# A change to a kernel

A Trainium2 kernel in raw Bass. Each change is traced through the code before it is run; then its result is given, and at the end why.

## The inputs

The reference program's inputs, by name, type and shape:

~~~text
dense_ctx: float32 [512, 16]
ids: int32 [512, 64]
tbl_0: float32 [12500, 16]
tbl_1: float32 [1000, 16]
tbl_2: float32 [1000, 16]
tbl_3: float32 [125000, 16]
tbl_4: float32 [12500, 16]
tbl_5: float32 [1250, 16]
tbl_6: float32 [12500, 16]
tbl_7: float32 [125000, 16]
tbl_8: float32 [1000, 16]
tbl_9: float32 [1250, 16]
tbl_10: float32 [125000, 16]
tbl_11: float32 [12500, 16]
tbl_12: float32 [1250, 16]
tbl_13: float32 [125000, 16]
tbl_14: float32 [1250, 16]
tbl_15: float32 [1000, 16]
tbl_16: float32 [1250, 16]
tbl_17: float32 [1250, 16]
tbl_18: float32 [12500, 16]
tbl_19: float32 [1000, 16]
tbl_20: float32 [12500, 16]
tbl_21: float32 [12500, 16]
tbl_22: float32 [12500, 16]
tbl_23: float32 [125000, 16]
tbl_24: float32 [1250, 16]
tbl_25: float32 [12500, 16]
tbl_26: float32 [125000, 16]
tbl_27: float32 [1000, 16]
tbl_28: float32 [1250, 16]
tbl_29: float32 [1000, 16]
tbl_30: float32 [125000, 16]
tbl_31: float32 [1250, 16]
tbl_32: float32 [125000, 16]
tbl_33: float32 [12500, 16]
tbl_34: float32 [125000, 16]
tbl_35: float32 [1000, 16]
tbl_36: float32 [1250, 16]
tbl_37: float32 [1000, 16]
tbl_38: float32 [12500, 16]
tbl_39: float32 [12500, 16]
tbl_40: float32 [1250, 16]
tbl_41: float32 [125000, 16]
tbl_42: float32 [125000, 16]
tbl_43: float32 [12500, 16]
tbl_44: float32 [1250, 16]
tbl_45: float32 [1000, 16]
tbl_46: float32 [12500, 16]
tbl_47: float32 [125000, 16]
tbl_48: float32 [12500, 16]
tbl_49: float32 [1000, 16]
tbl_50: float32 [125000, 16]
tbl_51: float32 [12500, 16]
tbl_52: float32 [12500, 16]
tbl_53: float32 [1000, 16]
tbl_54: float32 [12500, 16]
tbl_55: float32 [1250, 16]
tbl_56: float32 [1000, 16]
tbl_57: float32 [1000, 16]
tbl_58: float32 [1000, 16]
tbl_59: float32 [1250, 16]
tbl_60: float32 [12500, 16]
tbl_61: float32 [1250, 16]
tbl_62: float32 [1250, 16]
tbl_63: float32 [1000, 16]
W_top1: float32 [400, 512]
b_top1: float32 [512]
W_top2: float32 [512, 256]
b_top2: float32 [256]
W_top3: float32 [256, 1]
L0_rec_W0: float32 [4096, 128]
L0_rec_W1: float32 [8192, 128]
L0_rec_W2: float32 [8192, 128]
~~~

## The kernel

This version passes the check below.

~~~python
from contextlib import ExitStack
import numpy as np
import concourse.bass as bass
from concourse import mybir
ALU = mybir.AluOpType
ACT = mybir.ActivationFunctionType
AX = mybir.AxisListType
F32 = mybir.dt.float32
F32R = mybir.dt.float32r
I32 = mybir.dt.int32
P = 128
B = 512
F = 64
D = 16
N = 128
COLS = 512
SAMPLES = COLS // D
GROUPS = B // SAMPLES
TILES = COLS // P
TS = P // D
BLOCK = 4
BLOCKS = GROUPS // BLOCK
H1, H2 = 512, 256
QUAD = 4
QUADS = F // QUAD
SLOTS = TILES * QUADS
YBANKS = 4
ROTA = 5
ROTB = 4
TILES0 = [(kb, a) for kb in range(ROTB) for a in range(ROTA if kb == 0 else ROTA - 1)]
NT0 = len(TILES0)
ZBUFS = 3
ZHBUFS = 2
SPLIT = range(1, NT0, 2)
NSPLIT = len(SPLIT)
MIXED = [8]
DVE_QUADS = [q for q in range(QUADS) if q % 2 == 0]
ACT_QUADS = [q for q in range(QUADS) if q % 2 == 1 or q in MIXED]
POOL_QUADS = [q for q in range(QUADS) if q % 2 == 1][1:]
ND, NA, ADDS = len(DVE_QUADS), len(ACT_QUADS), len(POOL_QUADS)
TMPS = 3
FOLD_AFTER = {DVE_QUADS[1]: 0, DVE_QUADS[3]: 1, DVE_QUADS[4]: 2}
HIGH_SLOT = 5
LOW_SLOT = 10
XS3_SLOT = 4
XT_SLOT = 8
X_OUT_SLOT = 9
L0_SLOT = [18 + (n * 40) // (NT0 - 1) for n in range(NT0)]
Z_SLOT = [s - 8 for s in L0_SLOT]
ZHI_SLOT = [s - 6 for s in L0_SLOT]
ZLO_SLOT = [s - 4 for s in L0_SLOT]
COPY_SLOT = {2: 0, 3: 1, 4: 2}
HIGH0_SLOT = 59
LOW0_SLOT = 60
SUM_SLOT = 12
G_SLOT = 12
G_OUT_SLOT = 13
H_SLOT = 18
H_OUT_SLOT = 19
GX_USES = 2 + TILES
LEAD = 1
GX_END = GROUPS * GX_USES + BLOCKS - 2 + LEAD
def quads_before(quads, slot):
    return slot // QUADS * len(quads) + sum(q < slot % QUADS for q in quads)
AHEAD_D = LEAD - quads_before(DVE_QUADS, 1 - YBANKS)
AHEAD_A = LEAD - quads_before(ACT_QUADS, 1 - YBANKS)
def halves_done(k, quads):
    return k * (2 * TILES * ND) + 2 * (quads + AHEAD_D)
def act_done(k, quads):
    return k * (TILES * NA) + (quads + AHEAD_A)
def adds_done(k, adds):
    return k * (TILES * ADDS) + (adds + LEAD)
def folds_done(k, folds):
    return k * (3 * TILES) + (folds + LEAD)
def gx_count(k, block, uses):
    return k * GX_USES + block + (uses + LEAD)
def tmp_slot(t, a):
    return (t * (NA - 1) + a - 1) % TMPS
def in_loops(eng, group, phase):
    with eng.Fori(0, BLOCKS - 1, 1) as block:
        with eng.Fori(0, BLOCK, 1) as q:
            group(eng.snap(block * BLOCK + q), q, block, True)
        phase(block)
    last = BLOCKS - 1
    with eng.Fori(0, BLOCK - 1, 1) as q:
        group(eng.snap(q + last * BLOCK), q, last, True)
    group(GROUPS - 1, BLOCK - 1, last, False)
def dlrm(nc, tables, ids, id_base, mask, eye, w0a, w0b, w1, w2, dense, wt1, bt1, wt2, bt2, wt3, y):
    x_dram = nc.dram_tensor("x_scratch", (GROUPS, F, COLS), F32, kind="Internal").ap()
    with ExitStack() as ctx:
        def sb(name, shape, dt=F32):
            return ctx.enter_context(nc.sbuf_tensor(name, shape, dt))
        def psum(name, shape):
            return ctx.enter_context(nc.psum_tensor(name, shape, F32))
        def sem(name):
            return ctx.enter_context(nc.semaphore(name))
        h0sum = sb("h0sum", [P, B])
        h1sum = sb("h1sum", [P, SAMPLES + B])
        h2sum = sb("h2sum", [P, TS + B])
        ident = sb("ident", [P, P])
        rota = sb("rota", [P, ROTA, COLS])
        rotb = sb("rotb", [P, ROTB, COLS])
        w1_hi = sb("w1_hi", [P, F * N], F32R)
        w1_lo = sb("w1_lo", [P, F * N], F32R)
        w2_sb = sb("w2_sb", [P, F, N])
        w0 = sb("w0", [P, NT0 - NSPLIT, N])
        w0_hi = sb("w0_hi", [P, NSPLIT, N], F32R)
        w0_lo = sb("w0_lo", [P, NSPLIT, N], F32R)
        gbuf = sb("gbuf", [P, F, P + TS])
        base_sb = sb("base_sb", [P, D], I32)
        idx = sb("idx", [P, (GROUPS + 1) * D], I32)
        idx_now = sb("idx_now", [P, D], I32)
        raw = sb("raw", [P, D * D])
        xnext = sb("xnext", [P, TILES, F])
        xs = sb("xs", [P, TILES, F])
        mask_sb = sb("mask_sb", [P, TS])
        bd = sb("bd", [P, TS, F])
        z = sb("z", [P, ZBUFS, COLS])
        z_hi = sb("z_hi", [P, ZHBUFS, COLS], F32R)
        z_lo = sb("z_lo", [P, ZHBUFS, COLS], F32R)
        h0_hi = sb("h0_hi", [P, COLS], F32R)
        h0_lo = sb("h0_lo", [P, COLS], F32R)
        tmp = sb("tmp", [P, TMPS, QUAD * N])
        acc_d = sb("acc_d", [P, 2, QUAD * N])
        acc_p = sb("acc_p", [P, 2, QUAD * N])
        h1 = sb("h1", [P, TILES, N])
        yq = psum("yq", [P, YBANKS, QUAD * N])
        l0acc = psum("l0acc", [P, COLS])
        gx = psum("gx", [P, COLS])
        ids_in = sem("ids_in")
        idx_ready = sem("idx_ready")
        consts_in = sem("consts_in")
        w0_in = sem("w0_in")
        w0_summed = sem("w0_summed")
        w0_hi_ready = sem("w0_hi_ready")
        w0_ready = sem("w0_ready")
        w1_in = [sem("w1_in0"), sem("w1_in1")]
        w1_hi_ready = sem("w1_hi_ready")
        w1_lo_ready = sem("w1_lo_ready")
        w2_in = sem("w2_in")
        looked_up = sem("looked_up")
        idx_staged = sem("idx_staged")
        x_written = sem("x_written")
        xt_in = sem("xt_in")
        rotb_in = [sem(f"rotb_in{kb}") for kb in range(ROTB)]
        rota_in = [None] + [sem(f"rota_in{a}") for a in range(1, ROTA)]
        z_ready = sem("z_ready")
        z_used = sem("z_used")
        z_hi_ready = sem("z_hi_ready")
        z_lo_ready = sem("z_lo_ready")
        h0_hi_ready = sem("h0_hi_ready")
        h0_lo_ready = sem("h0_lo_ready")
        h0_summed = sem("h0_summed")
        xs_ready = sem("xs_ready")
        bd_ready = sem("bd_ready")
        y_ready = sem("y_ready")
        dve_half = sem("dve_half")
        act_quad = sem("act_quad")
        pool_add = sem("pool_add")
        fold = sem("fold")
        gx_ready = sem("gx_ready")
        gx_taken = sem("gx_taken")
        zeroed = sem("zeroed")
        first_x_out = sem("first_x_out")
        bd_zeroed = sem("bd_zeroed")
        weights_in = sem("weights_in")
        dense_turned = sem("dense_turned")
        dense_ready = sem("dense_ready")
        lin1 = sem("lin1")
        hid1_ready = sem("hid1_ready")
        lin2 = sem("lin2")
        hid2_ready = sem("hid2_ready")
        lin3 = sem("lin3")
        y_in_sbuf = sem("y_in_sbuf")
        y_out = sem("y_out")
        a_flat, b_flat = rota[:].rearrange("p a c -> p (a c)"), rotb[:].rearrange("p a c -> p (a c)")
        small = H1 + B + B // P * D
        wt1_sb = a_flat[:, 0:3 * H1].rearrange("p (k f) -> p k f", f=H1)
        wt2_sb = a_flat[:, 3 * H1:3 * H1 + H1 // P * H2].rearrange("p (k f) -> p k f", f=H2)
        wt1d_sb = b_flat[0:D, 0:H1]
        dense_t = b_flat[0:D, H1:H1 + B]
        dense_sb = b_flat[:, H1 + B:small].rearrange("p (b d) -> p b d", d=D)
        bt1_sb = b_flat[:, small:small + H1 // P]
        bt2_sb = b_flat[:, small + H1 // P:small + (H1 + H2) // P]
        wt3_sb = b_flat[:, small + (H1 + H2) // P:small + (H1 + 2 * H2) // P]
        hid1 = [acc_d[:, 0, :], acc_d[:, 1, :], acc_p[:, 0, :], acc_p[:, 1, :]]
        hid2 = [z[:, 0, :], z[:, 1, :]]
        y_sb = z[0:1, 2, :]
        lin2_bank = [gx, l0acc]
        w1_view = w1.rearrange("(i j) n -> j i n", j=P)
        w2_view = w2.rearrange("(i j) n -> j i n", j=P)
        start = gbuf[:].rearrange("p i b -> p (i b)")
        w0a_sb = start[:, 0:NT0 * N].rearrange("p (t n) -> p t n", n=N)
        w0b_sb = start[:, NT0 * N:2 * NT0 * N].rearrange("p (t n) -> p t n", n=N)
        ids_sb = start[:, 2 * NT0 * N:2 * NT0 * N + GROUPS * D].bitcast(I32)
        CH = F // 4
        stage = [w2_sb[:, 0:CH, :], w2_sb[:, CH:2 * CH, :]]
        block = ctx.enter_context(nc.Block())
        @block.sync
        def _(sp):
            for r in range(TILES):
                rows = slice(r * SAMPLES, (r + 1) * SAMPLES)
                sp.dma_start(ids_sb[rows, :].rearrange("s (g f) -> s g f", f=D),
                             ids[:, r * D:(r + 1) * D].rearrange("(g s) f -> s g f", s=SAMPLES)).then_inc(ids_in, 16)
            sp.dma_start(base_sb[:], id_base).then_inc(ids_in, 16)
            sp.dma_start(ident[:], eye).then_inc(consts_in, 16)
            sp.dma_start(mask_sb[:], mask).then_inc(consts_in, 16)
            sp.dma_start(w0a_sb, w0a).then_inc(w0_in, 16)
            sp.dma_start(w0b_sb, w0b).then_inc(w0_in, 16)
            for c in range(2):
                sp.dma_start(stage[c], w1_view[:, c * CH:(c + 1) * CH, :]).then_inc(w1_in[c], 16)
            def bring(g, z_done):
                sp.wait_ge(looked_up, g * (16 * D) + 16 * D)
                dst = x_dram[bass.ds(g, 1), :, :].rearrange("o (r f) (s d) -> (o r) s f d", f=D, d=D)
                for r in range(TILES):
                    sp.dma_start(dst[r], raw[r * SAMPLES:(r + 1) * SAMPLES, :].rearrange("s (f d) -> s f d", d=D)).then_inc(x_written, 16)
                sp.wait_ge(x_written, g * (16 * TILES) + 16 * TILES)
                if z_done is not None:
                    sp.wait_ge(z_ready, z_done)
                for h in range(2):
                    sp.dma_start(rota[h * F:(h + 1) * F, 0, :], x_dram[bass.ds(g, 1), :, :].rearrange("o f c -> (o f) c")).then_inc(xt_in, 16)
                sp.wait_ge(xt_in, g * 32 + 32)
                for kb in range(ROTB):
                    for h in range(2):
                        first = F - 2 * kb - (1 - h)
                        sp.dma_start(rotb[h * F:(h + 1) * F, kb, :], rota[first:first + F, 0, :]).then_inc(rotb_in[kb], 16)
                    for a in range(1, ROTA) if kb == 0 else ():
                        for h in range(2):
                            sp.dma_start(rota[h * F:(h + 1) * F, a, :], rota[8 * a:8 * a + F, 0, :]).then_inc(rota_in[a], 16)
            bring(0, None)
            bring(1, NT0 + LEAD)
            sp.wait_ge(w1_lo_ready, F // CH)
            sp.dma_start(w2_sb[:], w2_view).then_inc(w2_in, 16)
            with sp.Fori(1, GROUPS - 1, 1) as k:
                bring(k + 1, k * NT0 + (NT0 + LEAD))
            sp.wait_ge(z_ready, GROUPS * NT0 + LEAD)
            sp.dma_start(dense_sb, dense.rearrange("(b p) d -> p b d", p=P)).then_inc(weights_in, 16)
            sp.dma_start(wt1_sb, wt1[0:3 * P, :].rearrange("(k p) f -> p k f", p=P)).then_inc(weights_in, 16)
            sp.dma_start(wt1d_sb, wt1[3 * P:3 * P + D, :]).then_inc(weights_in, 16)
            sp.dma_start(wt2_sb, wt2.rearrange("(k p) f -> p k f", p=P)).then_inc(weights_in, 16)
            with nc.allow_non_contiguous_dma(reason="a few hundred words"):
                sp.dma_start(bt1_sb, bt1.rearrange("(k p) -> p k", p=P)).then_inc(weights_in, 16)
                sp.dma_start(bt2_sb, bt2.rearrange("(k p) -> p k", p=P)).then_inc(weights_in, 16)
                sp.dma_start(wt3_sb, wt3.rearrange("(k p) o -> p (k o)", p=P)).then_inc(weights_in, 16)
            sp.wait_ge(y_in_sbuf, 1)
            sp.dma_start(y.rearrange("b o -> o b"), y_sb).then_inc(y_out, 16)
            sp.wait_ge(y_out, 16)
        def lookups(first, last):
            for f in range(first, last):
                nc.gpsimd.indirect_dma_start(out=raw[:, f * D:(f + 1) * D], out_offset=None, in_=tables,
                                             in_offset=bass.IndirectOffsetOnAxis(ap=idx_now[:, f:f + 1], axis=0)).then_inc(looked_up, 16)
        @block.gpsimd
        def _(pool):
            def stage_idx(g):
                nc.gpsimd.tensor_copy(idx_now[:], idx[:, bass.ds(g * D, D)]).then_inc(idx_staged, 1)
                pool.wait_ge(idx_staged, g + 1)
            for s in (pool_add, bd_ready):
                nc.gpsimd.sem_inc(s, LEAD)
            nc.gpsimd.memset(idx[:, GROUPS * D:], 0)
            pool.wait_ge(ids_in, 16 * (TILES + 1))
            nc.gpsimd.tensor_tensor(idx[:, 0:GROUPS * D].rearrange("p (g f) -> p g f", f=D), ids_sb.rearrange("p (g f) -> p g f", f=D),
                                    base_sb[:].unsqueeze(1).to_broadcast([P, GROUPS, D]), ALU.add).then_inc(idx_ready, 1)
            pool.wait_ge(idx_ready, 1)
            stage_idx(0)
            lookups(0, D)
            nc.gpsimd.memset(bd[:], 0.0).then_inc(bd_zeroed, 1)
            pool.wait_ge(x_written, 16 * TILES)
            stage_idx(1)
            lookups(0, D)
            pool.wait_ge(bd_zeroed, 1)
            pool.wait_ge(zeroed, 3)
            pool.wait_ge(consts_in, 32)
            def group(k, q, block_, layer0):
                given = 0
                for t in range(TILES):
                    if layer0 and t == 0:
                        pool.wait_ge(x_written, k * (16 * TILES) + 2 * 16 * TILES)
                        stage_idx(k + 2)
                    for a, quad in enumerate(POOL_QUADS, 1):
                        scaled = ACT_QUADS.index(quad)
                        pool.wait_ge(act_quad, act_done(k, t * NA + scaled + 1))
                        if a > 1:
                            pool.wait_ge(pool_add, adds_done(k, t * ADDS + a - 1))
                        acc = acc_p[:, t % 2, :]
                        nc.gpsimd.tensor_tensor(acc, acc, tmp[:, tmp_slot(t, scaled), :], ALU.add).then_inc(pool_add, 1)
                        if a == ADDS:
                            pool.wait_ge(xs_ready, k * TILES + (t + 1 + LEAD))
                            pool.wait_ge(gx_ready, gx_count(k, block_, ([2, 4, 5, 6] if layer0 else [1, 3, 4, 5])[t]))
                            nc.gpsimd.tensor_tensor(bd[:], xs[:, t:t + 1, :].to_broadcast([P, TS, F]),
                                                    mask_sb[:].unsqueeze(2).to_broadcast([P, TS, F]), ALU.mult).then_inc(bd_ready, 1)
                        upto = min(D, -(-(t * ADDS + a) * D // ((TILES - 1) * ADDS)))
                        if layer0 and upto > given:
                            lookups(given, upto)
                            given = upto
            in_loops(pool, group, lambda block_: None)
            pool.wait_ge(looked_up, (GROUPS + 1) * 16 * D)
        @block.scalar
        def _(act):
            def copy(out, in_, done):
                nc.scalar.activation(out, in_, ACT.Copy).then_inc(done, 1)
            def high(g, part):
                cols = slice(0, 3 * P) if part == 0 else slice(3 * P, COLS)
                copy(h0_hi[:, cols], l0acc[:, cols], h0_hi_ready)
            def z_high(g, n):
                act.wait_ge(z_ready, g * NT0 + (n + 1 + LEAD))
                if not (isinstance(g, int) and g == 0 and n // 2 < ZHBUFS):
                    act.wait_ge(z_used, g * NT0 + max(0, n - 2 * ZHBUFS + 1))
                copy(z_hi[:, n // 2 % ZHBUFS, :], z[:, n % ZBUFS, :], z_hi_ready)
            def x_out(g, uses):
                act.wait_ge(gx_ready, uses)
                act.wait_ge(xs_ready, g * TILES + LEAD)
                copy(xnext[:], gx[:].rearrange("p (t h i) -> p t h i", h=2, i=F)[:, :, 0, :], gx_taken)
            for s in (gx_taken, h0_hi_ready, z_hi_ready):
                nc.scalar.sem_inc(s, LEAD)
            nc.scalar.sem_inc(act_quad, AHEAD_A)
            act.wait_ge(w0_summed, 4)
            copy(w0_hi[:], w0a_sb[:, 1:NT0:2, :], w0_hi_ready)
            for c in range(2):
                act.wait_ge(w1_in[c], 16)
                copy(w1_hi[:, c * CH * N:(c + 1) * CH * N], stage[c].rearrange("p i n -> p (i n)"), w1_hi_ready)
            for c in range(2, F // CH):
                act.wait_ge(w1_lo_ready, c - 1)
                act.dma_start(stage[c % 2], w1_view[:, c * CH:(c + 1) * CH, :]).then_inc(w1_in[c % 2], 16)
            for c in range(2, F // CH):
                act.wait_ge(w1_in[c % 2], 32)
                copy(w1_hi[:, c * CH * N:(c + 1) * CH * N], stage[c % 2].rearrange("p i n -> p (i n)"), w1_hi_ready)
            act.wait_ge(gx_ready, 1)
            copy(xnext[:], gx[:].rearrange("p (t h i) -> p t h i", h=2, i=F)[:, :, 0, :], first_x_out)
            for n in SPLIT:
                z_high(0, n)
            act.wait_ge(z_used, NT0)
            high(0, 0)
            def group(k, q, block_, layer0):
                uses = 0
                for s in range(SLOTS):
                    t, qd = s // QUADS, s % QUADS
                    if qd in ACT_QUADS:
                        a = ACT_QUADS.index(qd)
                        if a == 0:
                            act.wait_ge(xs_ready, k * TILES + (t + 1 + LEAD))
                            act.wait_ge(fold, folds_done(k, max(0, 3 * (t - 1) + 1)))
                            out = acc_p[:, t % 2, :]
                        else:
                            before = t * (NA - 1) + a - 1 - TMPS
                            if before < 0:
                                act.wait_ge(pool_add, adds_done(k, 0))
                                act.wait_ge(dve_half, halves_done(k, LEAD - AHEAD_D))
                            else:
                                tile, quad = before // (NA - 1), ACT_QUADS[before % (NA - 1) + 1]
                                if quad in MIXED:
                                    act.wait_ge(dve_half, halves_done(k, tile * ND + DVE_QUADS.index(quad) + 1))
                                else:
                                    act.wait_ge(pool_add, adds_done(k, tile * ADDS + POOL_QUADS.index(quad) + 1))
                            out = tmp[:, tmp_slot(t, a), :]
                        act.wait_ge(y_ready, k * SLOTS + (s + 1))
                        for m in range(QUAD):
                            i = qd * QUAD + m
                            ins = nc.scalar.activation(out[:, m * N:(m + 1) * N], yq[:, s % YBANKS, m * N:(m + 1) * N],
                                                       ACT.Copy, scale=xs[:, t, i:i + 1])
                        ins.then_inc(act_quad, 1)
                    if s == HIGH_SLOT:
                        act.wait_ge(h0_lo_ready, k * 2 + (1 + LEAD))
                        high(k, 1)
                    if layer0 and s == X_OUT_SLOT:
                        x_out(k + 1, gx_count(k, block_, 1))
                        uses += 1
                    if qd == G_OUT_SLOT:
                        uses += 1
                        act.wait_ge(gx_ready, gx_count(k, block_, uses))
                        copy(gbuf[:, :, bass.ds(q * (TILES * TS) + t * TS, TS)].rearrange("p i s -> p s i"),
                             gx[:].rearrange("p (s i) -> p s i", i=F), gx_taken)
                    if s == H_OUT_SLOT:
                        uses += 1
                        act.wait_ge(gx_ready, gx_count(k, block_, uses))
                        copy(h1sum[:, bass.ds(k * SAMPLES, SAMPLES)], gx[:, 0:SAMPLES], gx_taken)
                    for n in SPLIT if layer0 else ():
                        if s == ZHI_SLOT[n]:
                            z_high(k + 1, n)
                    if layer0 and s == HIGH0_SLOT:
                        act.wait_ge(z_used, k * NT0 + 2 * NT0)
                        act.wait_ge(y_ready, k * SLOTS + 3 * QUADS)
                        high(k + 1, 0)
            def phase(block_):
                act.wait_ge(gx_ready, gx_count(block_ * BLOCK + BLOCK, block_, 1))
                copy(h2sum[:, bass.ds(block_ * P, P)], gx[:, 0:P], gx_taken)
            in_loops(act, group, phase)
            act.wait_ge(dense_turned, 1)
            copy(dense_t, l0acc[0:D, :], dense_ready)
            act.wait_ge(gx_ready, GX_END + 1)
            copy(gbuf[:, :, P:].rearrange("p i s -> p s i"), gx[:].rearrange("p (s i) -> p s i", i=F), gx_taken)
            act.wait_ge(gx_ready, GX_END + 2)
            copy(h1sum[:, B:B + SAMPLES], gx[:, 0:SAMPLES], gx_taken)
            act.wait_ge(gx_ready, GX_END + 3)
            copy(h2sum[:, B - P:], gx[:, 0:P + TS], gx_taken)
            act.wait_ge(weights_in, 16 * 7)
            for m in range(H1 // P):
                act.wait_ge(lin1, m + 1)
                nc.scalar.activation(hid1[m], yq[:, m, :], ACT.Relu, bias=bt1_sb[:, m:m + 1]).then_inc(hid1_ready, 1)
            for m in range(H2 // P):
                act.wait_ge(lin2, m + 1)
                nc.scalar.activation(hid2[m], lin2_bank[m][:], ACT.Relu, bias=bt2_sb[:, m:m + 1]).then_inc(hid2_ready, 1)
        @block.vector
        def _(dve):
            def product(g, n):
                kb, a = TILES0[n]
                if a == 0:
                    dve.wait_ge(rotb_in[kb], g * 32 + 32)
                elif kb == 0:
                    dve.wait_ge(rota_in[a], g * 32 + 32)
                if not (isinstance(g, int) and g == 0 and n < ZBUFS):
                    dve.wait_ge(z_used, g * NT0 + max(0, n - ZBUFS + 1))
                nc.vector.tensor_tensor(z[:, n % ZBUFS, :], rotb[:, kb, :], rota[:, a, :], ALU.mult).then_inc(z_ready, 1)
            def z_low(g, n):
                dve.wait_ge(z_hi_ready, g * NSPLIT + (n // 2 + 1 + LEAD))
                half = n // 2 % ZHBUFS
                nc.vector.tensor_tensor(z_lo[:, half, :], z[:, n % ZBUFS, :], z_hi[:, half, :].bitcast(F32), ALU.subtract).then_inc(z_lo_ready, 1)
            def low(g, part):
                cols = slice(0, 3 * P) if part == 0 else slice(3 * P, COLS)
                dve.wait_ge(h0_hi_ready, g * 2 + (part + 1 + LEAD))
                nc.vector.tensor_tensor(h0_lo[:, cols], l0acc[:, cols], h0_hi[:, cols].bitcast(F32),
                                        ALU.subtract).then_inc(h0_lo_ready, 1)
            def sum_depths(g):
                nc.vector.tensor_reduce(h0sum[:, bass.ds(g * SAMPLES, SAMPLES)], l0acc[:].rearrange("p (s d) -> p s d", d=D),
                                        AX.X, ALU.add).then_inc(h0_summed, 1)
            def scalars(t):
                nc.vector.tensor_copy(xs[:, t, :], xnext[:, t, :]).then_inc(xs_ready, 1)
            for s in (h0_lo_ready, h0_summed, xs_ready, fold, z_ready, z_lo_ready):
                nc.vector.sem_inc(s, LEAD)
            nc.vector.memset(h1[:], 0.0).then_inc(zeroed, 1)
            nc.vector.memset(acc_d[:], 0.0).then_inc(zeroed, 1)
            nc.vector.memset(acc_p[:], 0.0).then_inc(zeroed, 1)
            dve.wait_ge(zeroed, 3)
            nc.vector.sem_inc(dve_half, 2 * AHEAD_D)
            dve.wait_ge(w0_in, 32)
            nc.vector.tensor_tensor(w0a_sb[0:F, 0, :], w0a_sb[0:F, 0, :], w0b_sb[0:F, 0, :], ALU.add).then_inc(w0_summed, 1)
            nc.vector.tensor_tensor(w0a_sb[F:P, NT0 - 1, :], w0a_sb[F:P, NT0 - 1, :], w0b_sb[F:P, NT0 - 1, :], ALU.add).then_inc(w0_summed, 1)
            nc.vector.tensor_tensor(w0a_sb[:, 1:ROTA - 1, :], w0a_sb[:, 1:ROTA - 1, :], w0b_sb[:, 1:ROTA - 1, :], ALU.add).then_inc(w0_summed, 1)
            nc.vector.tensor_tensor(w0a_sb[:, ROTA:NT0 - 1, :], w0a_sb[:, ROTA:NT0 - 1, :], w0b_sb[:, ROTA:NT0 - 1, :],
                                    ALU.add).then_inc(w0_summed, 1)
            dve.wait_ge(w0_summed, 4)
            nc.vector.tensor_copy(w0[:], w0a_sb[:, 0:NT0:2, :]).then_inc(w0_ready, 1)
            dve.wait_ge(w0_hi_ready, 1)
            nc.vector.tensor_tensor(w0_lo[:], w0a_sb[:, 1:NT0:2, :], w0_hi[:].bitcast(F32), ALU.subtract).then_inc(w0_ready, 1)
            def w1_low(c):
                cols = slice(c * CH * N, (c + 1) * CH * N)
                dve.wait_ge(w1_hi_ready, c + 1)
                nc.vector.tensor_tensor(w1_lo[:, cols], stage[c % 2].rearrange("p i n -> p (i n)"), w1_hi[:, cols].bitcast(F32),
                                        ALU.subtract).then_inc(w1_lo_ready, 1)
            for c in range(F // CH):
                w1_low(c)
            for n in range(NT0):
                product(0, n)
                if n - 1 in SPLIT:
                    z_low(0, n - 1)
            dve.wait_ge(first_x_out, 1)
            for t in range(TILES - 1):
                scalars(t)
            low(0, 0)
            def fold_step(k, t, step):
                par, acc, slot = (t + 1) % 2, acc_d[:, (t + 1) % 2, :], (t - 1) % TILES
                if step == 0:
                    dve.wait_ge(pool_add, adds_done(k, t * ADDS))
                    dve.wait_ge(dve_half, halves_done(k, t * ND))
                    nc.vector.tensor_tensor(acc, acc, acc_p[:, par, :], ALU.add).then_inc(fold, 1)
                elif step == 1:
                    dve.wait_ge(fold, folds_done(k, 3 * t + 1))
                    nc.vector.tensor_tensor(acc[:, 0:2 * N], acc[:, 0:2 * N], acc[:, 2 * N:4 * N], ALU.add).then_inc(fold, 1)
                else:
                    dve.wait_ge(fold, folds_done(k, 3 * t + 2))
                    nc.vector.tensor_tensor(h1[:, slot, :], acc[:, 0:N], acc[:, N:2 * N], ALU.add).then_inc(fold, 1)
            def group(k, q_, block_, layer0):
                for s in range(SLOTS):
                    t, q = s // QUADS, s % QUADS
                    if q - 1 in MIXED:
                        j = DVE_QUADS.index(q - 1)
                        dve.wait_ge(act_quad, act_done(k, t * NA + ACT_QUADS.index(q - 1) + 1))
                        dve.wait_ge(dve_half, halves_done(k, t * ND + j))
                        acc = acc_d[:, t % 2, :]
                        nc.vector.tensor_tensor(acc, acc, tmp[:, tmp_slot(t, ACT_QUADS.index(q - 1)), :], ALU.add).then_inc(dve_half, 2)
                    if q in DVE_QUADS and q not in MIXED:
                        j = DVE_QUADS.index(q)
                        dve.wait_ge(y_ready, k * SLOTS + (s + 1))
                        if j == 0:
                            dve.wait_ge(xs_ready, k * TILES + (t + 1 + LEAD))
                            dve.wait_ge(fold, folds_done(k, 3 * t))
                        for m in range(QUAD):
                            i = q * QUAD + m
                            part, out = yq[:, s % YBANKS, m * N:(m + 1) * N], acc_d[:, t % 2, m * N:(m + 1) * N]
                            if j == 0:
                                ins = nc.vector.tensor_scalar(out, part, xs[:, t, i:i + 1], None, ALU.mult)
                            else:
                                if m % 2 == 0:
                                    dve.wait_ge(dve_half, halves_done(k, t * ND + j - 1) + (m // 2 + 1))
                                ins = nc.vector.scalar_tensor_tensor(out=out, in0=part, scalar=xs[:, t, i:i + 1], in1=out,
                                                                     op0=ALU.mult, op1=ALU.add)
                            if m % 2 == 1:
                                ins.then_inc(dve_half, 1)
                    if s == XS3_SLOT:
                        dve.wait_ge(act_quad, act_done(k, 0))
                        dve.wait_ge(dve_half, halves_done(k, 0))
                        dve.wait_ge(bd_ready, k * TILES + LEAD)
                        scalars(TILES - 1)
                    if s == LOW_SLOT:
                        low(k, 1)
                    if s == SUM_SLOT:
                        sum_depths(k)
                    if q in FOLD_AFTER:
                        if FOLD_AFTER[q] == 2:
                            dve.wait_ge(gx_ready, gx_count(k, block_, 0) if t == 0 else gx_count(k, block_, (3 if layer0 else 2) + t - 1))
                        fold_step(k, t, FOLD_AFTER[q])
                    if layer0:
                        for n in range(NT0):
                            if s == Z_SLOT[n]:
                                product(k + 1, n)
                            if s == ZLO_SLOT[n] and n in SPLIT:
                                z_low(k + 1, n)
                        if t == TILES - 1 and q in COPY_SLOT:
                            c = COPY_SLOT[q]
                            dve.wait_ge(act_quad, act_done(k, (c + 1) * NA))
                            dve.wait_ge(dve_half, halves_done(k, (c + 1) * ND))
                            dve.wait_ge(bd_ready, k * TILES + (c + 1 + LEAD))
                            dve.wait_ge(gx_taken, gx_count(k, block_, 1))
                            scalars(c)
                        if s == LOW0_SLOT:
                            low(k + 1, 0)
            in_loops(dve, group, lambda block_: None)
            dve.wait_ge(gx_ready, GX_END)
            for step in range(3):
                fold_step(GROUPS, 0, step)
            dve.wait_ge(lin3, 1)
            nc.vector.tensor_copy(y_sb, yq[0:1, 0, :]).then_inc(y_in_sbuf, 1)
        @block.tensor
        def _(pe):
            def turn(g, taken):
                pe.wait_ge(xt_in, g * 32 + 32)
                if taken is not None:
                    pe.wait_ge(gx_taken, taken)
                for t in range(TILES):
                    ins = nc.tensor.transpose(gx[:, t * P:(t + 1) * P], rota[:, 0, t * P:(t + 1) * P], ident[:])
                ins.then_inc(gx_ready, 1)
            def contract0(g, n):
                if n == 0 and not (isinstance(g, int) and g == 0):
                    pe.wait_ge(h0_lo_ready, g * 2 + LEAD)
                    pe.wait_ge(h0_summed, g + LEAD)
                if n in SPLIT:
                    pe.wait_ge(z_lo_ready, g * NSPLIT + (n // 2 + 1 + LEAD))
                    hi = z_hi[:, n // 2 % ZHBUFS, :]
                    nc.tensor.matmul(l0acc[:], w0_hi[:, n // 2, :], hi, start=False, stop=False)
                    nc.tensor.matmul(l0acc[:], w0_lo[:, n // 2, :], hi, start=False, stop=False)
                    nc.tensor.matmul(l0acc[:], w0_hi[:, n // 2, :], z_lo[:, n // 2 % ZHBUFS, :], start=False, stop=False).then_inc(z_used, 1)
                else:
                    pe.wait_ge(z_ready, g * NT0 + (n + 1 + LEAD))
                    nc.tensor.matmul(l0acc[:], w0[:, n // 2, :], z[:, n % ZBUFS, :],
                                     start=(n == 0), stop=(n == NT0 - 1)).then_inc(z_used, 1)
            def g_product(t):
                nc.tensor.matmul(gx[:], h1[:, (t - 1) % TILES, :], bd[:].rearrange("p s i -> p (s i)"),
                                 start=True, stop=True).then_inc(gx_ready, 1)
            def sum_h1():
                for t in range(TILES):
                    ins = nc.tensor.matmul(gx[:, t * TS:(t + 1) * TS], h1[:, t, :], mask_sb[:], start=True, stop=True)
                ins.then_inc(gx_ready, 1)
            pe.wait_ge(consts_in, 32)
            turn(0, None)
            pe.wait_ge(w0_ready, 2)
            for n in range(NT0):
                contract0(0, n)
            pe.wait_ge(w1_lo_ready, F // CH)
            pe.wait_ge(zeroed, 3)
            pe.wait_ge(first_x_out, 1)
            pe.wait_ge(bd_zeroed, 1)
            def group(k, q_, block_, layer0):
                uses = 0
                for s in range(SLOTS):
                    t, q = s // QUADS, s % QUADS
                    if q == 0:
                        pe.wait_ge(h0_lo_ready, k * 2 + (LEAD + (1 if t < TILES - 1 else 2)))
                    before = s - YBANKS
                    if before % QUADS in DVE_QUADS and before % QUADS not in MIXED:
                        pe.wait_ge(dve_half, halves_done(k, quads_before(DVE_QUADS, before + 1)))
                    else:
                        pe.wait_ge(act_quad, act_done(k, quads_before(ACT_QUADS, before + 1)))
                    lhs = slice(t * P, (t + 1) * P)
                    rhs = slice(q * QUAD * N, (q + 1) * QUAD * N)
                    bank = yq[:, s % YBANKS, :]
                    nc.tensor.matmul(bank, h0_hi[:, lhs], w1_hi[:, rhs], start=True, stop=False)
                    nc.tensor.matmul(bank, h0_hi[:, lhs], w1_lo[:, rhs], start=False, stop=False)
                    nc.tensor.matmul(bank, h0_lo[:, lhs], w1_hi[:, rhs], start=False, stop=True).then_inc(y_ready, 1)
                    if layer0:
                        if s == XT_SLOT:
                            turn(k + 1, gx_count(k, block_, uses))
                            uses += 1
                        for n in range(NT0):
                            if s == L0_SLOT[n]:
                                contract0(k + 1, n)
                    if q == G_SLOT:
                        pe.wait_ge(gx_taken, gx_count(k, block_, uses))
                        pe.wait_ge(fold, folds_done(k, 3 * t + 3))
                        pe.wait_ge(bd_ready, k * TILES + (t + LEAD))
                        g_product(t)
                        uses += 1
                    if s == H_SLOT:
                        pe.wait_ge(gx_taken, gx_count(k, block_, uses))
                        sum_h1()
                        uses += 1
            def phase(block_):
                pe.wait_ge(w2_in, 16)
                pe.wait_ge(gx_taken, gx_count(block_ * BLOCK + BLOCK, block_, 0))
                layer2(P)
            def layer2(samples):
                for i in range(F):
                    ins = nc.tensor.matmul(gx[:, 0:samples], w2_sb[:, i, :], gbuf[:, i, 0:samples], start=(i == 0), stop=(i == F - 1))
                ins.then_inc(gx_ready, 1)
            in_loops(pe, group, phase)
            def lin1_term(ms, weight, features, last=False):
                for m in ms:
                    ins = nc.tensor.matmul(yq[:, m, :], weight[:, m * P:(m + 1) * P], features, start=weight is first_weight, stop=last)
                    if last:
                        ins.then_inc(lin1, 1)
            first_weight = wt1_sb[:, 0, :]
            all_m = range(H1 // P)
            pe.wait_ge(weights_in, 16 * 7)
            pe.wait_ge(h0_lo_ready, GROUPS * 2 + LEAD)
            pe.wait_ge(h0_summed, GROUPS + LEAD)
            for c in range(B // P):
                ins = nc.tensor.transpose(l0acc[0:D, c * P:(c + 1) * P], dense_sb[:, c, :], ident[:])
            ins.then_inc(dense_turned, 1)
            pe.wait_ge(dve_half, halves_done(GROUPS, 0))
            pe.wait_ge(act_quad, act_done(GROUPS, 0))
            lin1_term(all_m, first_weight, h0sum[:])
            pe.wait_ge(gx_taken, GX_END)
            pe.wait_ge(fold, folds_done(GROUPS, 3))
            pe.wait_ge(bd_ready, GROUPS * TILES + LEAD)
            g_product(0)
            pe.wait_ge(dense_ready, 1)
            lin1_term(all_m[:2], wt1d_sb, dense_t)
            pe.wait_ge(gx_taken, GX_END + 1)
            sum_h1()
            lin1_term(all_m[2:], wt1d_sb, dense_t)
            pe.wait_ge(gx_taken, GX_END + 2)
            layer2(P + TS)
            lin1_term(all_m, wt1_sb[:, 1, :], h1sum[:, SAMPLES:])
            pe.wait_ge(gx_taken, GX_END + 3)
            lin1_term(all_m, wt1_sb[:, 2, :], h2sum[:, TS:], last=True)
            for m in range(H2 // P):
                for n in all_m:
                    pe.wait_ge(hid1_ready, n + 1)
                    ins = nc.tensor.matmul(lin2_bank[m][:], wt2_sb[:, n, m * P:(m + 1) * P], hid1[n], start=(n == 0), stop=(n == all_m[-1]))
                ins.then_inc(lin2, 1)
            for m in range(H2 // P):
                pe.wait_ge(hid2_ready, m + 1)
                ins = nc.tensor.matmul(yq[0:1, 0, :], wt3_sb[:, m:m + 1], hid2[m], start=(m == 0), stop=(m == H2 // P - 1))
            ins.then_inc(lin3, 1)
def kernel(**inputs):
    import concourse.bacc as _bacc
    from concourse.bass_utils import run_bass_kernel_spmd as _run
    a = {name: np.ascontiguousarray(x) for name, x in inputs.items()}
    tables = np.concatenate([a[f"tbl_{f}"] for f in range(F)], axis=0)
    starts = np.cumsum([0] + [a[f"tbl_{f}"].shape[0] for f in range(F - 1)]).astype(np.int32)
    id_base = np.repeat(starts.reshape(TILES, D), SAMPLES, axis=0)
    part = np.arange(P)
    shift = np.stack([2 * kb + (part < F) for kb in range(ROTB)], 1)
    first = np.stack([(part + 8 * r) % F for _, r in TILES0], 1)
    second = np.stack([(part - shift[:, kb]) % F for kb, _ in TILES0], 1)
    w0 = a["L0_rec_W0"]
    mask = (part[:, None] // D == np.arange(TS)).astype(np.float32)
    arrays = {
        "tables": tables, "ids": a["ids"], "id_base": id_base, "mask": mask, "eye": np.eye(P, dtype=np.float32),
        "w0a": w0[first * F + second], "w0b": w0[second * F + first], "w1": a["L0_rec_W1"], "w2": a["L0_rec_W2"],
        "dense": a["dense_ctx"], "wt1": a["W_top1"], "bt1": a["b_top1"], "wt2": a["W_top2"], "bt2": a["b_top2"], "wt3": a["W_top3"],
    }
    nc = _bacc.Bacc("TRN2", target_bir_lowering=False, num_devices=1)
    args = [nc.dram_tensor(f"{n}_dram", x.shape, mybir.dt.from_np(x.dtype), kind="ExternalInput").ap() for n, x in arrays.items()]
    args.append(nc.dram_tensor("y_dram", (B, 1), F32, kind="ExternalOutput").ap())
    dlrm(nc, *args)
    r = _run(nc, [{f"{n}_dram": x for n, x in arrays.items()}], core_ids=[0])
    return r.results[0]["y_dram"]
~~~

## The check

Each version is built for the chip and then run in the instruction-level simulator with its race detector on. The run must end, and the outputs must be finite and agree with the reference within bounds. A version can fail by a data race, a semaphore race, a deadlock, NaN or inf, wrong values, a read of memory that it has not written, or a refusal by the build. The simulator fills memory that was never written with NaN and refuses most reads of bytes that still belong to an earlier tile.

## Change 1, to the kernel above

~~~diff
--- before.py
+++ after.py
@@ -44,7 +44,7 @@
 LOW_SLOT = 10
 XS3_SLOT = 4
 XT_SLOT = 8
-X_OUT_SLOT = 9
+X_OUT_SLOT = 8
 L0_SLOT = [18 + (n * 40) // (NT0 - 1) for n in range(NT0)]
 Z_SLOT = [s - 8 for s in L0_SLOT]
 ZHI_SLOT = [s - 6 for s in L0_SLOT]
@@ -59,6 +59,8 @@
 H_OUT_SLOT = 19
 GX_USES = 2 + TILES
 LEAD = 1
+XPARTS = 2
+X_WRITTEN = 16 * TILES * XPARTS
 GX_END = GROUPS * GX_USES + BLOCKS - 2 + LEAD
 def quads_before(quads, slot):
     return slot // QUADS * len(quads) + sum(q < slot % QUADS for q in quads)
@@ -138,7 +140,7 @@
         w1_hi_ready = sem("w1_hi_ready")
         w1_lo_ready = sem("w1_lo_ready")
         w2_in = sem("w2_in")
-        looked_up = sem("looked_up")
+        looked_up = [sem(f"looked_up{part}") for part in range(XPARTS)]
         idx_staged = sem("idx_staged")
         x_written = sem("x_written")
         xt_in = sem("xt_in")
@@ -210,11 +212,14 @@
             for c in range(2):
                 sp.dma_start(stage[c], w1_view[:, c * CH:(c + 1) * CH, :]).then_inc(w1_in[c], 16)
             def bring(g, z_done):
-                sp.wait_ge(looked_up, g * (16 * D) + 16 * D)
                 dst = x_dram[bass.ds(g, 1), :, :].rearrange("o (r f) (s d) -> (o r) s f d", f=D, d=D)
-                for r in range(TILES):
-                    sp.dma_start(dst[r], raw[r * SAMPLES:(r + 1) * SAMPLES, :].rearrange("s (f d) -> s f d", d=D)).then_inc(x_written, 16)
-                sp.wait_ge(x_written, g * (16 * TILES) + 16 * TILES)
+                src = raw[:].rearrange("s (f d) -> s f d", d=D)
+                for part in range(XPARTS):
+                    fields = slice(part * D // XPARTS, (part + 1) * D // XPARTS)
+                    sp.wait_ge(looked_up[part], (g + 1) * (16 * D // XPARTS))
+                    for r in range(TILES):
+                        sp.dma_start(dst[r][:, fields, :], src[r * SAMPLES:(r + 1) * SAMPLES, fields, :]).then_inc(x_written, 16)
+                sp.wait_ge(x_written, g * X_WRITTEN + X_WRITTEN)
                 if z_done is not None:
                     sp.wait_ge(z_ready, z_done)
                 for h in range(2):
@@ -248,7 +253,7 @@
         def lookups(first, last):
             for f in range(first, last):
                 nc.gpsimd.indirect_dma_start(out=raw[:, f * D:(f + 1) * D], out_offset=None, in_=tables,
-                                             in_offset=bass.IndirectOffsetOnAxis(ap=idx_now[:, f:f + 1], axis=0)).then_inc(looked_up, 16)
+                                             in_offset=bass.IndirectOffsetOnAxis(ap=idx_now[:, f:f + 1], axis=0)).then_inc(looked_up[f * XPARTS // D], 16)
         @block.gpsimd
         def _(pool):
             def stage_idx(g):
@@ -264,7 +269,7 @@
             stage_idx(0)
             lookups(0, D)
             nc.gpsimd.memset(bd[:], 0.0).then_inc(bd_zeroed, 1)
-            pool.wait_ge(x_written, 16 * TILES)
+            pool.wait_ge(x_written, X_WRITTEN)
             stage_idx(1)
             lookups(0, D)
             pool.wait_ge(bd_zeroed, 1)
@@ -274,7 +279,7 @@
                 given = 0
                 for t in range(TILES):
                     if layer0 and t == 0:
-                        pool.wait_ge(x_written, k * (16 * TILES) + 2 * 16 * TILES)
+                        pool.wait_ge(x_written, k * X_WRITTEN + 2 * X_WRITTEN)
                         stage_idx(k + 2)
                     for a, quad in enumerate(POOL_QUADS, 1):
                         scaled = ACT_QUADS.index(quad)
@@ -293,7 +298,8 @@
                             lookups(given, upto)
                             given = upto
             in_loops(pool, group, lambda block_: None)
-            pool.wait_ge(looked_up, (GROUPS + 1) * 16 * D)
+            for part in range(XPARTS):
+                pool.wait_ge(looked_up[part], (GROUPS + 1) * 16 * D // XPARTS)
         @block.scalar
         def _(act):
             def copy(out, in_, done):
@@ -303,8 +309,7 @@
                 copy(h0_hi[:, cols], l0acc[:, cols], h0_hi_ready)
             def z_high(g, n):
                 act.wait_ge(z_ready, g * NT0 + (n + 1 + LEAD))
-                if not (isinstance(g, int) and g == 0 and n // 2 < ZHBUFS):
-                    act.wait_ge(z_used, g * NT0 + max(0, n - 2 * ZHBUFS + 1))
+                act.wait_ge(z_used, g * NT0 + max(0, n - 2 * ZHBUFS + 1))
                 copy(z_hi[:, n // 2 % ZHBUFS, :], z[:, n % ZBUFS, :], z_hi_ready)
             def x_out(g, uses):
                 act.wait_ge(gx_ready, uses)
@@ -326,8 +331,6 @@
                 copy(w1_hi[:, c * CH * N:(c + 1) * CH * N], stage[c % 2].rearrange("p i n -> p (i n)"), w1_hi_ready)
             act.wait_ge(gx_ready, 1)
             copy(xnext[:], gx[:].rearrange("p (t h i) -> p t h i", h=2, i=F)[:, :, 0, :], first_x_out)
-            for n in SPLIT:
-                z_high(0, n)
             act.wait_ge(z_used, NT0)
             high(0, 0)
             def group(k, q, block_, layer0):
@@ -411,7 +414,7 @@
                     dve.wait_ge(z_used, g * NT0 + max(0, n - ZBUFS + 1))
                 nc.vector.tensor_tensor(z[:, n % ZBUFS, :], rotb[:, kb, :], rota[:, a, :], ALU.mult).then_inc(z_ready, 1)
             def z_low(g, n):
-                dve.wait_ge(z_hi_ready, g * NSPLIT + (n // 2 + 1 + LEAD))
+                dve.wait_ge(z_hi_ready, (g - 1) * NSPLIT + (n // 2 + 1 + LEAD))
                 half = n // 2 % ZHBUFS
                 nc.vector.tensor_tensor(z_lo[:, half, :], z[:, n % ZBUFS, :], z_hi[:, half, :].bitcast(F32), ALU.subtract).then_inc(z_lo_ready, 1)
             def low(g, part):
@@ -450,8 +453,6 @@
                 w1_low(c)
             for n in range(NT0):
                 product(0, n)
-                if n - 1 in SPLIT:
-                    z_low(0, n - 1)
             dve.wait_ge(first_x_out, 1)
             for t in range(TILES - 1):
                 scalars(t)
@@ -542,8 +543,11 @@
                 if n == 0 and not (isinstance(g, int) and g == 0):
                     pe.wait_ge(h0_lo_ready, g * 2 + LEAD)
                     pe.wait_ge(h0_summed, g + LEAD)
-                if n in SPLIT:
-                    pe.wait_ge(z_lo_ready, g * NSPLIT + (n // 2 + 1 + LEAD))
+                if isinstance(g, int) and g == 0:
+                    pe.wait_ge(z_ready, n + 1 + LEAD)
+                    nc.tensor.matmul(l0acc[:], w0a_sb[:, n, :], z[:, n % ZBUFS, :], start=(n == 0), stop=(n == NT0 - 1)).then_inc(z_used, 1)
+                elif n in SPLIT:
+                    pe.wait_ge(z_lo_ready, (g - 1) * NSPLIT + (n // 2 + 1 + LEAD))
                     hi = z_hi[:, n // 2 % ZHBUFS, :]
                     nc.tensor.matmul(l0acc[:], w0_hi[:, n // 2, :], hi, start=False, stop=False)
                     nc.tensor.matmul(l0acc[:], w0_lo[:, n // 2, :], hi, start=False, stop=False)
@@ -561,9 +565,10 @@
                 ins.then_inc(gx_ready, 1)
             pe.wait_ge(consts_in, 32)
             turn(0, None)
-            pe.wait_ge(w0_ready, 2)
+            pe.wait_ge(w0_summed, 4)
             for n in range(NT0):
                 contract0(0, n)
+            pe.wait_ge(w0_ready, 2)
             pe.wait_ge(w1_lo_ready, F // CH)
             pe.wait_ge(zeroed, 3)
             pe.wait_ge(first_x_out, 1)
~~~

### Trace

Step 1. The hunks in order.
- X_OUT_SLOT goes from 9 to 8 (ACT copy of gx into xnext, increments gx_taken).
- XPARTS = 2 and X_WRITTEN = 16\*4\*2 = 128.
- looked_up becomes two semaphores.
- `bring` stores raw to x_dram in two field halves, so 8 DMAs instead of 4.
- lookups picks `looked_up[f * XPARTS // D]`.
- Three Pool waits are rescaled: prologue x_written, in-group x_written, final looked_up.
- z_high loses its group-0 exception, and the ACT prologue loses its z_high loop.
- z_low waits on `(g - 1) * NSPLIT`, and the DVE prologue loses its z_low calls.
- contract0 for integer g = 0 uses w0a_sb in fp32. Other split tiles wait on `(g - 1) * NSPLIT`.
- PE waits on w0_summed 4 before the prologue contraction and on w0_ready 2 after it.

Step 2. X_OUT_SLOT = 8. Can ACT block at slot 8 on something that needs ACT to go further? At s = 8, quad 8 is in ACT_QUADS, so its activations come first. Then x_out(k+1) waits for gx_ready at gx_count(k, block, 1) and xs_ready at (k+1)\*4+1. PE issues the slot 8 matmuls and then `turn`, because XT_SLOT is 8. `turn` waits on gx_taken with uses = 0, which belongs to the previous group or phase. It also waits on xt_in for k+1, whose lookups were issued in Pool's group k-1 (or the prologue) and whose products gate is `k * NT0 + (NT0 + LEAD)`, i.e. products through group k, made during group k-1. None of that needs ACT past slot 8.
For xs_ready: LEAD 1, prologue 3, then 4 per group, so the value is 4+4k on entry and 5+4k after scalars(3) at DVE slot 4. The need is 4k+5. Slot 4 waits only for previous-group counts and early slots. No cycle forms.

Step 3. Is xnext overwritten too early? scalars(3) is its last reader for group k, and the 4k+5 wait covers it. The readers for k+1 wait for `gx_count(k, block_, 1)` on gx_taken. x_out is still the first gx use in the group (next are slots 13 and 19), so the numbering holds.

Step 4. looked_up. f = 0..7 gives 0 and f = 8..15 gives 1: 8 DMAs of 16, so 128 each per group. bring(0) waits for 128, bring(1) for 256, bring(15) for 2048. Pool's last wait is 17\*256//2 = 2176, and the groups looked up are 0 to 16, which is 17\*128. Could increments of a later group fill an earlier wait? Lookups of g+1 are issued only after x_written reaches (g+1)\*128. SP issues the last four stores of g only after both looked_up waits passed, so each wait sees full counts from one group.

Step 5. The stores. dst[r] is [s 32, f 16, d 16], and `[:, fields, :]` gives [32, 8, 16]. The source `src[r*32:(r+1)*32, fields, :]` has the same shape, partitions are in dim 0, and the last dim is 16 contiguous floats. Part 0 reads raw columns 0..127 while gathers may still write 128..255: disjoint bytes. Eight DMAs give 128 on x_written, and SP waits for g\*128+128 before it reads x_dram back. Pool waits 128 in the prologue and k\*128+256 in group k: for k = 0 that is bring(1), for k = 14 it is 2048, bring(15). The bring for k = 14 happens in SP's loop value 14. idx_now and raw are rewritten only after those waits, which imply every earlier gather has landed.

Step 6. Prologue contraction. The odd tiles used w0_hi and w0_lo, and now use `w0a_sb[:, n, :]`, the summed fp32 weight that both were split from. Even tiles used w0, a copy of `w0a_sb[:, 0:NT0:2, :]`, so the index n agrees. Both operands are F32. start is at n = 0 and stop at n = 16, one bank, so the sum is the same and finite.
Are the bytes ready? DVE waits w0_in 32, does four adds with w0_summed each, and PE waits for 4. Rows not summed (tile 0 upper half, tile 16 lower half) come from the DMA, which is ordered through DVE's wait.

Step 7. w0a_sb lives in gbuf. Does a later gbuf write overtake PE's new reads? ACT writes gbuf first at slot 13 of group 0, after `act.wait_ge(z_used, NT0)` = 17, attached to PE's last contraction. DVE's reads of w0a_sb for w0 and w0_lo finish before w0_ready 2, which PE waits for before the group whose gx_ready ACT needs. Both kinds of read are closed.

Step 8. The removed group-0 waits: ACT on z_ready and z_used, DVE on z_hi_ready, PE on z_lo_ready. In group 0 z is read by PE alone. product(0, 3) waits z_used 1 and product(0, 16) waits 14, so buffer n%3 is free each time. PE waits z_ready n+2, which is LEAD plus n+1 products. rota row 0 is overwritten by bring(1) after z_ready 18. product(0,16) had z_used 14, and matmuls complete in program order after turn(0), so the transposes have finished.

Step 9. Counts from group 1. z_hi_ready starts at 1. z_low(1,1) waits 0\*8+2, met by the first z_high. z_low(1,15) waits 9, and z_low(2,1) waits 10. z_lo_ready is the same on PE: 2, 9, 10, up to 15 groups giving 121. The last group has layer0 False. z_high(1,1) and (1,3) wait z_used 17, and (1,5) waits 19, i.e. tiles 0 and 1 of group 1, with tile 1 the previous user of that z_hi half. z_lo inherits this through z_hi_ready. g is a register expression in the groups, so the `isinstance` branch is taken only in the prologue.

Step 10. Does PE in group 1 read w0, w0_hi, w0_lo safely? `pe.wait_ge(w0_ready, 2)` now stands before the groups, and DVE's second increment follows its wait on w0_hi_ready.

Step 11. Startup cycle check. DVE reaches the products after w1_low, which needs only ACT's copies and DMAs. ACT then waits gx_ready 1, and then z_used 17. PE needs w0_summed, xt_in and z_ready. DVE needs first_x_out only after all products. Every chain moves forward. There is one semaphore more, 54 in all, and no new SBUF tensor.

Step 12. The riskiest new access is PE's fp32 read of w0a_sb inside gbuf. It is closed by `act.wait_ge(z_used, NT0)` and by `pe.wait_ge(w0_summed, 4)`. Next is the split raw store, closed by per-half semaphores and the full x_written count. No fault is found on any traced schedule, so the forecast is a pass, with a small residue for builder treatment of the sliced dynamic DMAs.

Verdict before the run: it passes the check (chance of passing: 90 in 100).

### Result

The version passed the check.

## Why change 1 passed

A near version failed with a semaphore race:

~~~text
SemaphoreRace: SP (I-64) waits for semaphore $112 looked_up >= 128, which can be met by Pool (I-239) (incremented it to 16), Pool (I-242) (incremented it to 32), Pool (I-245) (incremented it to 48), Pool (I-248) (incremented it to 64), Pool (I-251) (incremented it to 80), Pool (I-254) (incremented it to 96), Pool (I-257) (incremented it to 112), Pool (I-260) (incremented it to 128) and also by Pool (I-263) (incremented it to 144), Pool (I-266) (incremented it to 160), Pool (I-269) (incremented it to 176), Pool (I-272) (incremented it to 192), Pool (I-275) (incremented it to 208), Pool (I-278) (incremented it to 224), Pool (I-281) (incremented it to 240), Pool (I-284) (incremented it to 256): [cut]
~~~

From that version to this one:

~~~diff
--- before.py
+++ after.py
@@ -141,5 +141,5 @@
         w1_lo_ready = sem("w1_lo_ready")
         w2_in = sem("w2_in")
-        looked_up = sem("looked_up")
+        looked_up = [sem(f"looked_up{part}") for part in range(XPARTS)]
         idx_staged = sem("idx_staged")
         x_written = sem("x_written")
@@ -217,5 +217,5 @@
                 for part in range(XPARTS):
                     fields = slice(part * D // XPARTS, (part + 1) * D // XPARTS)
-                    sp.wait_ge(looked_up, g * (16 * D) + 16 * fields.stop)
+                    sp.wait_ge(looked_up[part], (g + 1) * (16 * D // XPARTS))
                     for r in range(TILES):
                         sp.dma_start(dst[r][:, fields, :], src[r * SAMPLES:(r + 1) * SAMPLES, fields, :]).then_inc(x_written, 16)
@@ -254,5 +254,5 @@
             for f in range(first, last):
                 nc.gpsimd.indirect_dma_start(out=raw[:, f * D:(f + 1) * D], out_offset=None, in_=tables,
-                                             in_offset=bass.IndirectOffsetOnAxis(ap=idx_now[:, f:f + 1], axis=0)).then_inc(looked_up, 16)
+                                             in_offset=bass.IndirectOffsetOnAxis(ap=idx_now[:, f:f + 1], axis=0)).then_inc(looked_up[f * XPARTS // D], 16)
         @block.gpsimd
         def _(pool):
@@ -299,5 +299,6 @@
                             given = upto
             in_loops(pool, group, lambda block_: None)
-            pool.wait_ge(looked_up, (GROUPS + 1) * 16 * D)
+            for part in range(XPARTS):
+                pool.wait_ge(looked_up[part], (GROUPS + 1) * 16 * D // XPARTS)
         @block.scalar
         def _(act):
~~~

The riskiest edit is the split of the store of `raw`. SP now stores fields 0 to 7 while the gathers of fields 8 to 15 may still be in flight.

It holds because of `sp.wait_ge(looked_up[part], (g + 1) * (16 * D // XPARTS))`, together with the increment on `looked_up[f * XPARTS // D]`. Each semaphore gets 8 × 16 = 128 per group. The gathers of the next group start only after `x_written` reaches its full 128 per group. So a wait for 128(g+1) equals everything that can have been added, and only that half's gathers can meet it.

The near version kept one semaphore and waited for `g * (16 * D) + 16 * fields.stop`, which is 128 for the first half of group 0. All sixteen gathers add to that semaphore with no wait between them. The message names SP (I-64) waiting for 128. Pool I-239 to I-260 can meet it, and "also" I-263 to I-284, the second eight.

The rule comes from the message. The Trainium skill's DMA page agrees: DMAs in flight on one semaphore can fill each other's count, and engines finish independently.

The passing kernel was protected by waiting for `g * (16 * D) + 16 * D`, the total of all gathers issued.

On a chip. No chip run of this version is shown, and a pass in the simulator leaves that open.

The trace in hindsight. One detail is false: step 6 names only half of tile 0 and half of tile 16 as not summed, but the four adds also skip the whole of tile 4 (`1:ROTA - 1` ends at tile 3 and `ROTA:NT0 - 1` begins at tile 5). Tile 4 also comes straight from the DMA, ordered through DVE's wait on `w0_in`, so the step's conclusion stands.

Step 4 decided it. It recounts to 8 × 16 = 128 per half and group, 2048 at `bring(15)` and 2176 at Pool's last wait. It also asks whether a later group could fill an earlier wait and closes that with `x_written`. It does not spell out that the other half of the same group was the nearer danger, though "which is 128 each per group" on separate semaphores covers it.

Steps 6 to 9 close the fp32 prologue: `w0_summed` 4, `z_used` 17, and `z_hi_ready` 2, 9 and 10 all recount.

The result settles, for the checker, the doubt in step 12 about builder treatment of the sliced DMAs.

To carry over. When one store after a batch of DMA gathers is split into partial stores, check that every increment a partial wait does not count is ordered after that wait or after the increments it counts; a prefix count on a semaphore shared with later gathers that are ordered after neither does not identify which ones landed.
